# A change to a kernel

A Trainium2 kernel in raw Bass. Each change is traced through the code before it is run; then its result is given, and at the end why.

## The inputs

The reference program's inputs, by name, type and shape:

~~~text
L0_attn_inputs: float32 [32, 256, 128]
L0_attn_Wq: float32 [128, 64]
L0_attn_Wk: float32 [128, 64]
L0_attn_Wg1: float32 [128, 16]
L0_attn_Wg2: float32 [16, 64]
L0_attn_Wv: float32 [128, 128]
L0_attn_Wg: float32 [128, 128]
L0_attn_bg: float32 [128]
L0_attn_Wo: float32 [128, 128]
L0_ffn_gate_w: float32 [8, 128]
L0_ffn_w1: float32 [8, 128, 512]
L0_ffn_w2: float32 [8, 512, 128]
~~~

## The kernel

This version passes the check below. Parts that the changes do not touch are left out, as marked.

~~~python
from contextlib import ExitStack
import concourse.bass as bass
import numpy as np
from concourse import mybir
F32 = mybir.dt.float32
F32R = mybir.dt.float32r
BF16 = mybir.dt.bfloat16
I32 = mybir.dt.int32
U32 = mybir.dt.uint32
ALU = mybir.AluOpType
ACT = mybir.ActivationFunctionType
AX = mybir.AxisListType
P = 128
D = 128
H, DK, DV = 16, 4, 8
HK = H * DK
NB, L = 32, 256
TOKENS = NB * L
E, F = 8, 512
FT = F // P
EPS = 1e-5
GATE_NORM = 16.0
UNIT = 512
TL = UNIT // P
UNITS = TOKENS // UNIT
G = 4
TS = 256
ST = TS // P
TILES = (2 * TOKENS - E) // TS + E
REGION = TOKENS + TS
RB = 4
DUMP = E * REGION
ROW = D + 4
F_DEST, F_EXPERT, F_DW, F_W1 = D, D + 1, D + 2, D + 3
NOWHERE = 1.0e6
CG = 4
TT = TOKENS // P
GROUPS = TT // CG
RC = 4
class Step:
    def __init__(self, i, c, m=2):
        self.i, self.c, self.m = i, c, m
    def __add__(self, k):
        return Step(self.i, self.c + k, self.m)
    def __sub__(self, k):
        return Step(self.i, self.c - k, self.m)
    @property
    def n(self):
        return self.i * self.m + self.c
    def of(self, k):
        return self.c % k
    def turns(self, k):
        return self.i * (self.m // k) + self.c // k
    @property
    def par(self):
        return self.of(2)
    @property
    def half(self):
        return self.turns(2)
def wait(eng, sem, value):
    if isinstance(value, int) and value <= 0:
        return
    eng.wait_ge(sem, value)
def steps(eng, first, loop_from, loop_to, last, m, body):
    loop_to -= (loop_to - loop_from) % m
    for s in range(first, loop_from):
        body(Step(s // m, s % m, m), s)
    with eng.Fori(loop_from // m, loop_to // m) as i:
        for c in range(m):
            body(Step(i, c, m), None)
    for s in range(loop_to, last + 1):
        body(Step(s // m, s % m, m), s)
def has(s, k, count):
    return s is None or 0 <= s - k < count
SETUP = {"ident": P, "Wg1": 16, "Wv": D, "bg": 1}
OTHERS = {"center": G * P, "tri": 2 * P, "numbers": 4 * E, "Wo": D, "gate_w": E}
def build(nc, x, projections, setup, others, Wg2, w1, w2, out):
    with ExitStack() as ctx:
        def sb(name, shape, dt=F32):
            return ctx.enter_context(nc.sbuf_tensor(name, shape, dt))
        def sb_twice(name, rounded, shape):
            with nc.sbuf_tensor(name, shape, F32) as first:
                pass
            return first, sb(rounded, shape, F32R)
        def sem(name):
            return ctx.enter_context(nc.semaphore(name))
        rows = nc.dram_tensor("expert_rows", (DUMP + TS, ROW), F32).ap()
        ybuf = nc.dram_tensor("expert_out", (2 * TOKENS, D), F32).ap()
        ps = ctx.enter_context(nc.psum_tensor("ps", [P, 8, 512], F32))
        kbank, dbank, zbank, qbank = (ps[:, b, :] for b in range(4))
        vbank = (kbank, dbank, qbank, kbank)
        tbank, obank, wbank = ps[:, 4, :], ps[:, 5, :], ps[:, 6, :]
        lbank = ps[:, 7, 0:TL * E]
        pbank = ps[:, 7, 64:64 + TL * E]
        def columns(name, widths):
            whole, parts, at = sb(name, [P, sum(widths.values())]), [], 0
            for width in widths.values():
                parts.append(whole[:, at:at + width])
                at += width
            return whole, parts
        setup_c, (idn, wg1, wv_c, bgc) = columns("setup_c", SETUP)
        others_c, (cen, tri_f, iota_e, wo, gw) = columns("others_c", OTHERS)
        wv = wv_c.rearrange("p (g j h) -> p g j h", g=G, j=2)
        cen = cen.rearrange("p (g d) -> p g d", g=G)
        iota_e = iota_e.rearrange("p (n e) -> p n e", e=E)
        tri_b = sb("tri_b", [P, 2, P], BF16)
        WK, WQ, WG, WD, WV = range(5)
        wx = sb("wx", [P, WV + G, P])
        wxp = sb("wxp", [P, 2, WV + G, P], F32R)
        wg1t = sb("wg1t", [16, P])
        wg2 = sb("wg2", [16, HK])
        nbg = sb("nbg", [P, 1])
        eps = sb("eps", [P, 2])
        w1s, w1lo = sb_twice("w1s", "w1lo", [P, E, F])
        w1hi = sb("w1hi", [P, E, F], F32R)
        w2s = sb("w2s", [P, E, FT, D])
        xs = sb("xs", [P, 2, TL, D])
        xr = sb("xr", [P, 2, TL, D])
        xt = sb("xt", [P, 2, 2, UNIT], F32R)
        ks = sb("ks", [P, 2, UNIT])
        qs = sb("qs", [P, 2, UNIT])
        soft = sb("soft", [P, 2, UNIT])
        dec = sb("dec", [P, 2, UNIT])
        kv = sb("kv", [P, G, UNIT])
        state, stage_b = sb_twice("state", "stage_b", [P, 2, G, UNIT])
        gsig = sb("gsig", [P, UNIT])
        gate = sb("gate", [P, 2, UNIT])
        osq = sb("osq", [P, UNIT])
        hss = sb("hss", [P, TL * H])
        hln = sb("hln", [P, TL * H])
        hrs = sb("hrs", [P, TL * H])
        on = sb("on", [P, 2, UNIT])
        go = sb("go", [P, UNIT])
        st6 = sb("st6", [P, TL, 6])
        mv = sb("mv", [P, TL, 2])
        lln = sb("lln", [P, TL])
        lrs = sb("lrs", [P, TL])
        lsh = sb("lsh", [P, TL])
        ys = sb("ys", [P, 2, TL, ROW])
        yres = sb("yres", [P, TT, D])
        yt = sb("yt", [P, UNIT])
        m8 = sb("m8", [P, TL, 8])
        i8 = sb("i8", [P, TL, 8], U32)
        idf = sb("idf", [P, TL, 2])
        oneh = sb("oneh", [P, TL, 2, E])
        mask = sb("mask", [P, TL, E], BF16)
        msum = sb("msum", [P, E])
        carry = sb("carry", [P, E], BF16)
        wd = sb("wd", [P, TL])
        we = sb("we", [P, TL])
        we1 = sb("we1", [P, TL])
        w0 = sb("w0", [P, TL])
        w1f = sb("w1f", [P, TL])
        sbase = sb("sbase", [P, TL, E])
        sprod = sb("sprod", [P, TL, 2, E])
        slotf = sb("slotf", [P, TL * 2])
        slot = sb("slot", [P, 2, TL * 2], I32)
        dest_i = sb("dest_i", [P, TT], I32)
        dest = sb("dest", [P, TT])
        padrow = sb("padrow", [P, ST, ROW])
        iop_i = sb("iop_i", [P, 1], I32)
        iop = sb("iop", [P, 1])
        iot_i = sb("iot_i", [P, TILES], I32)
        iot = sb("iot", [P, TILES])
        padi = sb("padi", [P, E], I32)
        cnti = sb("cnti", [P, E], I32)
        cnts = sb("cnts", [P, E], I32)
        ntf = sb("ntf", [P, E])
        tend = sb("tend", [P, E])
        tstep = sb("tstep", [P, E])
        flat_kv = kv[:].rearrange("p g t -> p (g t)")
        tge, tgs = (flat_kv[:, k * TILES * E:(k + 1) * TILES * E].rearrange("p (t e) -> p t e", e=E) for k in range(2))
        texp = sb("texp", [P, TILES])
        trow = sb("trow", [P, TILES])
        row_i = sb("row_i", [P, TILES], I32)
        exp_i = sb("exp_i", [P, TILES], I32)
        xl = sb("xl", [P, RB, ST, ROW])
        xb = sb("xb", [P, 2, 2, TS], F32R)
        wb1 = stage_b[:, 1].rearrange("p (u a) f -> p u a f", u=2)
        hb = kv[:].rearrange("p (u a) (f t) -> p u (a f) t", u=2, f=2)
        yo = sb("yo", [P, RB, ST, D])
        fsel = sb("fsel", [P, ST])
        fwd = sb("fwd", [P, ST])
        fw = sb("fw", [P, RB, ST])
        fdst = sb("fdst", [P, RB, ST], I32)
        y0 = state[:, 0].rearrange("p r (t d) -> p r t d", d=D)
        y1 = state[:, 1].rearrange("p r (t d) -> p r t d", d=D)
        cs6 = sb("cs6", [P, CG, 6])
        cmv = sb("cmv", [P, 2, CG, 2])
        cln = sb("cln", [P, CG])
        crs = sb("crs", [P, 2, CG])
        csh = sb("csh", [P, 2, CG])
        const_in = sem("const_in")
        expert_in = sem("expert_in")
        dump_in = sem("dump_in")
        x_in = [sem("x_in0"), sem("x_in1")]
        xr_in = [sem("xr_in0"), sem("xr_in1")]
        setup_pool = sem("setup_pool")
        setup_dve = sem("setup_dve")
        nbg_sb = sem("nbg_sb")
        pool_passed, dve_passed = sem("pool_passed"), sem("dve_passed")
        wg1t_ps = sem("wg1t_ps")
        wdec_ps = sem("wdec_ps")
        xt_ps, xt_sb, xrest_sb = sem("xt_ps"), sem("xt_sb"), sem("xrest_sb")
        k_ps, d_ps, q_ps, z_ps, v_ps = (sem(s) for s in ("k_ps", "d_ps", "q_ps", "z_ps", "v_ps"))
        k_sb, q_sb = sem("k_sb"), sem("q_sb")
        abs_sb, sexp_sb, sln_sb, lsd_sb, lsz_sb, dec_sb, gsig_sb, gate_sb = (
            sem(s) for s in ("abs_sb", "sexp_sb", "sln_sb", "lsd_sb", "lsz_sb", "dec_sb", "gsig_sb", "gate_sb"))
        kv_sb, scan_sb, qst_sb = sem("kv_sb"), sem("scan_sb"), sem("qst_sb")
        o_ps, osq_sb, hss_sb, hln_sb, hrs_sb, on_sb = (
            sem(s) for s in ("o_ps", "osq_sb", "hss_sb", "hln_sb", "hrs_sb", "on_sb"))
        on_t, go_sb, wo_ps = sem("on_t"), sem("go_sb"), sem("wo_ps")
        lchain, lln_sb, lrs_sb, lsh_sb, y_sb = (
            sem(s) for s in ("lchain", "lln_sb", "lrs_sb", "lsh_sb", "y_sb"))
        w1hi_sb, w1lo_sb = sem("w1hi_sb"), sem("w1lo_sb")
        y_t, yt_sb, lg_ps, yres_sb = sem("y_t"), sem("yt_sb"), sem("lg_ps"), sem("yres_sb")
        rchain, mask_sb, wd_sb, we_sb, wchain = (
            sem(s) for s in ("rchain", "mask_sb", "wd_sb", "we_sb", "wchain"))
        carry_sb, pos_ps, schain, slot_sb, field_sb, ef_sb, dest_sb = (
            sem(s) for s in ("carry_sb", "pos_ps", "schain", "slot_sb", "field_sb", "ef_sb", "dest_sb"))
        scattered = [sem("scattered0"), sem("scattered1")]
        cnt_ps, tchain, pad_sb, table_sb, padded = (
            sem(s) for s in ("cnt_ps", "tchain", "pad_sb", "table_sb", "padded"))
        rows_in = [sem(f"rows_in{k}") for k in range(RB)]
        bx_ps, bx_sb, bw_sb = sem("bx_ps"), sem("bx_sb"), sem("bw_sb")
        h_ps, h_sb, yo_ps, yo_sb = (sem(s) for s in ("h_ps", "h_sb", "yo_ps", "yo_sb"))
        fchain, field_read = sem("fchain"), sem("field_read")
        returned = [sem(f"returned{k}") for k in range(RB)]
        y_in = [sem(f"y_in{k}") for k in range(RC)]
        ya_sb, yr_sb, cchain, cln_sb, crs_sb, csh_sb, co_sb, cl_sb = (
            sem(s) for s in ("ya_sb", "yr_sb", "cchain", "cln_sb", "crs_sb", "csh_sb", "co_sb", "cl_sb"))
        stored = sem("stored")
        CONSTS = [(setup_c[:], setup), (wg2[:], Wg2), (wx[:, WK:WG + 1, :], projections), (others_c[:], others)]
        SA = (0, 4, UNITS - 2, UNITS + 1, 2)
        SB = (0, 4, TILES - 1, TILES + 1, RB)
        SC = (0, 4, GROUPS, GROUPS - 1, RC)
        block = ctx.enter_context(nc.Block())
        def settle(eng):
            eng.sem_inc(pool_passed if eng is nc.gpsimd else dve_passed, 1)
        @block.sync
        def _(sp):
            def load_x(s, k):
                if not has(k, 0, UNITS):
                    return
                wait(sp, xt_ps, s.n - 1)
                sp.dma_start(xs[:, s.par], x[bass.ds(s.n, 1)].rearrange("u p t d -> (u p) t d")
                             ).then_inc(x_in[s.par], 16)
            def load_xr(s, k):
                if not has(k, 0, UNITS):
                    return
                wait(sp, wo_ps, s.n - 1)
                sp.dma_start(xr[:, s.par], x[bass.ds(s.n, 1)].rearrange("u p t d -> (u p) t d")
                             ).then_inc(xr_in[s.par], 16)
            load_x(Step(0, 0), 0)
            for dst, src in CONSTS:
                sp.dma_start(dst, src).then_inc(const_in, 16)
            load_x(Step(0, 1), 1)
            load_xr(Step(0, 0), 0)
            load_xr(Step(0, 1), 1)
            sp.dma_start(w1s[:], w1.rearrange("e d f -> d e f")).then_inc(expert_in, 16)
            for e in range(E):
                sp.dma_start(w2s[:, e], w2[e].rearrange("(t p) d -> p t d", p=P)).then_inc(expert_in, 16)
            sp.wait_ge(setup_pool, 4)
            sp.dma_start(rows[DUMP:DUMP + TS, :].rearrange("(t p) d -> p t d", p=P), padrow[:]).then_inc(dump_in, 16)
            def body(s, k):
                load_x(s, k)
                load_xr(s, k)
            steps(sp, 2, 2, UNITS, UNITS - 1, 2, body)
            sp.wait_ge(pad_sb, 1)
            for e in range(E):
                at = sp.value_load(padi[0:1, e:e + 1], min_val=0, max_val=DUMP - TS)
                sp.dma_start(rows[bass.ds(at, TS), :].rearrange("(t p) d -> p t d", p=P),
                             padrow[:]).then_inc(padded, 16)
            for q in scattered:
                sp.wait_ge(q, UNITS // 2 * TL * 2 * 16)
            sp.wait_ge(padded, 16 * E)
            sp.wait_ge(dump_in, 16)
            sp.wait_ge(table_sb, 2)
            def load_rows(s, k):
                if not has(k, 0, TILES):
                    return
                wait(sp, bx_ps, s.n - RB + 1)
                wait(sp, field_read, s.n - RB + 1)
                at = sp.value_load(row_i[0:1, bass.ds(s.n, 1)], min_val=0, max_val=DUMP)
                sp.dma_start(xl[:, s.of(RB)], rows[bass.ds(at, TS), :].rearrange("(t p) d -> p t d", p=P)
                             ).then_inc(rows_in[s.of(RB)], 16)
            steps(sp, 0, 4, TILES, TILES - 1, RB, load_rows)
            for r, q in enumerate(returned):
                sp.wait_ge(q, len(range(r, TILES, RB)) * ST * 16)
            yv = ybuf.rearrange("(c p t) d -> c p (t d)", c=2, p=P)
            def load_y(s, k):
                if has(k, 0, GROUPS):
                    wait(sp, yr_sb, s.n - RC + 1)
                    for c, buf in enumerate((y0, y1)):
                        sp.dma_start(buf[:, s.of(RC)].rearrange("p t d -> p (t d)"),
                                     yv[c, :, bass.ds(s.n * (CG * D), CG * D)]).then_inc(y_in[s.of(RC)], 16)
            steps(sp, 0, 4, GROUPS, GROUPS - 1, RC, load_y)
        @block.gpsimd
        def _(pool):
            nc.gpsimd.memset(padrow[:, :, 0:D], 0.0).then_inc(setup_pool, 1)
            nc.gpsimd.memset(padrow[:, :, F_DW:ROW], 0.0).then_inc(setup_pool, 1)
            nc.gpsimd.memset(padrow[:, :, F_DEST:F_DEST + 1], NOWHERE).then_inc(setup_pool, 1)
            nc.gpsimd.memset(padrow[:, :, F_EXPERT:F_EXPERT + 1], -1.0).then_inc(setup_pool, 1)
            nc.gpsimd.iota(iop_i[:], [[0, 1]], base=0, channel_multiplier=1).then_inc(setup_pool, 1)
            nc.gpsimd.iota(iot_i[:], [[1, TILES]], base=0, channel_multiplier=0).then_inc(setup_pool, 1)
            nc.gpsimd.iota(dest_i[:], [[1, TT]], base=TOKENS, channel_multiplier=TT).then_inc(setup_pool, 1)
            def products(s, k):
                if not has(k, 0, UNITS):
                    return
                pool.wait_ge(q_sb, s.n + 1)
                for g in range(G):
                    pool.wait_ge(scan_sb, s.n * G + g + 1)
                    nc.gpsimd.tensor_tensor(state[:, s.par, g], qs[:, s.par], state[:, s.par, g],
                                            ALU.mult).then_inc(qst_sb, 1)
            def scatter(s, k):
                if not has(k, 0, UNITS):
                    return
                pool.wait_ge(y_sb, (s.n + 1) * TL)
                pool.wait_ge(field_sb, (s.n + 1) * 2)
                pool.wait_ge(ef_sb, s.n + 1)
                pool.wait_ge(dest_sb, s.n + 1)
                pool.wait_ge(slot_sb, s.n + 1)
                settle(pool)
                for t in range(TL):
                    for c in range(2):
                        m = 2 * t + c
                        pool.indirect_dma_start(
                            out=rows, out_offset=bass.IndirectOffsetOnAxis(ap=slot[:, s.par, m:m + 1], axis=0),
                            in_=ys[:, s.par, t, :], in_offset=None).then_inc(scattered[s.par], 16)
            def body(s, k):
                products(s, k)
                scatter(s - 2, None if k is None else k - 2)
            steps(pool, *SA, body)
            def give_back(s, k):
                if not has(k, 2, TILES):
                    return
                s = s - 2
                pool.wait_ge(yo_sb, (s.n + 1) * ST)
                settle(pool)
                for t in range(ST):
                    pool.indirect_dma_start(
                        out=ybuf, out_offset=bass.IndirectOffsetOnAxis(ap=fdst[:, s.of(RB), t:t + 1], axis=0),
                        in_=yo[:, s.of(RB), t, :], in_offset=None, bounds_check=2 * TOKENS - 1,
                        oob_is_err=False).then_inc(returned[s.of(RB)], 16)
            steps(pool, *SB, give_back)
            def add_up(s, k):
                if not has(k, 0, GROUPS):
                    return
                pool.wait_ge(y_in[s.of(RC)], (s.turns(RC) + 1) * 32)
                nc.gpsimd.tensor_tensor(y0[:, s.of(RC)], y0[:, s.of(RC)], y1[:, s.of(RC)], ALU.add
                                        ).then_inc(ya_sb, 1)
            steps(pool, *SC, add_up)
        @block.scalar
        def _(act):
            nc.scalar.preload_act_table_set("natural_log_exp_and_others")
            act.wait_ge(const_in, 16 * len(CONSTS))
            nc.scalar.activation(nbg[:], bgc, ACT.Copy, scale=-1.0).then_inc(nbg_sb, 1)
            act.wait_ge(nbg_sb, 1)
            act.wait_ge(setup_dve, 12 + G)
            def copy_xt(s, k):
                if has(k, 0, UNITS):
                    act.wait_ge(xt_ps, s.n + 1)
                    wait(act, v_ps, (s.n - 1) * G)
                    nc.scalar.activation(xt[:, s.par, 0], tbank, ACT.Copy).then_inc(xt_sb, 1)
            def softplus_in(s, k):
                if not has(k, 0, UNITS):
                    return
                act.wait_ge(d_ps, s.n + 1)
                wait(act, dec_sb, s.n)
                nc.scalar.activation(soft[:, 0], dbank, ACT.Abs).then_inc(abs_sb, 1)
                act.wait_ge(z_ps, s.n + 1)
                wait(act, gsig_sb, s.n)
                nc.scalar.activation(soft[:, 1], zbank, ACT.Abs, bias=bgc).then_inc(abs_sb, 1)
            def softplus(s, k):
                if not has(k, 0, UNITS):
                    return
                act.wait_ge(abs_sb, s.n * 2 + 2)
                nc.scalar.activation(soft[:], soft[:], ACT.Exp, scale=-1.0).then_inc(sexp_sb, 1)
                act.wait_ge(sexp_sb, s.n + 1)
                nc.scalar.activation(soft[:], soft[:], ACT.Ln, bias=1.0).then_inc(sln_sb, 1)
            def copy_k(s, k):
                if has(k, 0, UNITS):
                    act.wait_ge(k_ps, s.n + 1)
                    wait(act, kv_sb, (s.n - 1) * G)
                    nc.scalar.activation(ks[:, s.par], kbank, ACT.Copy, scale=DK ** -0.5).then_inc(k_sb, 1)
            def decay_exp(s, k):
                if not has(k, 0, UNITS):
                    return
                act.wait_ge(lsd_sb, s.n + 1)
                wait(act, scan_sb, (s.n - 1) * G)
                nc.scalar.activation(dec[:, s.par].rearrange("p (b l) -> p b l", l=L)[:, :, 1:],
                                     soft[:, 0].rearrange("p (b l) -> p b l", l=L)[:, :, 1:],
                                     ACT.Exp, scale=1.0 / GATE_NORM).then_inc(dec_sb, 1)
            def gate_exp(s, k):
                if has(k, 0, UNITS):
                    act.wait_ge(lsz_sb, s.n + 1)
                    wait(act, gate_sb, s.n)
                    nc.scalar.activation(gsig[:], soft[:, 1], ACT.Exp, bias=bgc).then_inc(gsig_sb, 1)
            def copy_q(s, k):
                if has(k, 0, UNITS):
                    act.wait_ge(q_ps, s.n + 1)
                    wait(act, qst_sb, (s.n - 1) * G)
                    nc.scalar.activation(qs[:, s.par], qbank, ACT.Copy).then_inc(q_sb, 1)
            def square(s, k):
                if has(k, 0, UNITS):
                    act.wait_ge(o_ps, s.n + 1)
                    wait(act, on_sb, s.n)
                    nc.scalar.activation(osq[:], obank, ACT.Square).then_inc(osq_sb, 1)
            def root(src, tmp, dst, bias, tmp_sb, dst_sb, n):
                nc.scalar.activation(tmp, src, ACT.Ln, bias=bias).then_inc(tmp_sb, 1)
                act.wait_ge(tmp_sb, n + 1)
                nc.scalar.activation(dst, tmp, ACT.Exp, scale=-0.5).then_inc(dst_sb, 1)
            def head_root(s, k):
                if has(k, 0, UNITS):
                    act.wait_ge(hss_sb, s.n + 1)
                    wait(act, on_sb, s.n)
                    root(hss[:], hln[:], hrs[:], eps[:, 1:2], hln_sb, hrs_sb, s.n)
            def layer_root(s, k):
                if has(k, 0, UNITS):
                    act.wait_ge(lchain, (s.n + 1) * 8)
                    wait(act, y_sb, s.n * TL)
                    root(mv[:, :, 1], lln[:], lrs[:], eps[:, 0:1], lln_sb, lrs_sb, s.n)
            def layer_apply(s, k):
                if not has(k, 0, UNITS):
                    return
                act.wait_ge(lsh_sb, s.n + 1)
                if k is None or k >= 2:
                    act.wait_ge(scattered[s.par], s.half * (TL * 2 * 16))
                    act.wait_ge(yres_sb, s.n - 1)
                    act.wait_ge(y_t, s.n - 1)
                for t in range(TL):
                    nc.scalar.activation(ys[:, s.par, t, 0:D], wbank[:, t * D:(t + 1) * D], ACT.Identity,
                                         bias=lsh[:, t:t + 1], scale=lrs[:, t:t + 1]).then_inc(y_sb, 1)
            def split_lead():
                act.wait_ge(expert_in, 16 * (1 + E))
                for e in range(0, E, 2):
                    nc.scalar.activation(w1hi[:, e:e + 2, :], w1s[:, e:e + 2, :], ACT.Copy).then_inc(w1hi_sb, 1)
            def copy_yt(s, k):
                if has(k, 0, UNITS):
                    act.wait_ge(y_t, s.n + 1)
                    wait(act, lg_ps, s.n)
                    nc.scalar.activation(yt[:], tbank, ACT.Copy).then_inc(yt_sb, 1)
            def keep_y(s, k):
                if has(k, 0, UNITS):
                    act.wait_ge(y_sb, (s.n + 1) * TL)
                    nc.scalar.activation(yres[:, bass.ds(s.n * TL, TL), :], ys[:, s.par, :, 0:D],
                                         ACT.Copy).then_inc(yres_sb, 1)
            def weight_exp(s, k):
                if has(k, 0, UNITS):
                    act.wait_ge(wd_sb, s.n + 1)
                    wait(act, field_sb, s.n * 2)
                    nc.scalar.activation(we[:], wd[:], ACT.Exp).then_inc(we_sb, 1)
            def row_fields(s, k):
                if not has(k, 0, UNITS):
                    return
                act.wait_ge(rchain, s.n * 11 + 9)
                if k is None or k >= 2:
                    act.wait_ge(scattered[s.par], s.half * (TL * 2 * 16))
                nc.scalar.activation(ys[:, s.par, :, F_DEST], dest[:, bass.ds(s.n * TL, TL)], ACT.Copy
                                     ).then_inc(dest_sb, 1)
                nc.scalar.activation(ys[:, s.par, :, F_EXPERT], idf[:, :, 0], ACT.Copy).then_inc(ef_sb, 1)
            for stage in (copy_xt, copy_k, softplus_in, copy_q, softplus):
                stage(Step(0, 0), 0)
            def body(s, k):
                k1, k2, kn = (None,) * 3 if k is None else (k - 1, k - 2, k + 1)
                decay_exp(s, k)
                layer_apply(s - 2, k2)
                square(s - 1, k1)
                copy_yt(s - 2, k2)
                gate_exp(s, k)
                head_root(s - 1, k1)
                copy_xt(s + 1, kn)
                keep_y(s - 2, k2)
                copy_k(s + 1, kn)
                softplus_in(s + 1, kn)
                weight_exp(s - 2, k2)
                copy_q(s + 1, kn)
                row_fields(s - 2, k2)
                if k == UNITS:
                    split_lead()
                softplus(s + 1, kn)
                layer_root(s - 1, k1)
            steps(act, *SA, body)
            nc.scalar.preload_act_table(ACT.Silu)
            def silu(s, k):
                if not has(k, 0, TILES):
                    return
                for b in range(2):
                    act.wait_ge(h_ps, s.n * 2 + b + 1)
                    if b == 0:
                        wait(act, yo_ps, s.n - 1)
                    nc.scalar.activation(hb[:, s.par, 2 * b:2 * b + 2, :].rearrange("p f t -> p (f t)"),
                                         ps[:, 2 * s.par + b, :], ACT.Silu).then_inc(h_sb, 1)
            def weigh(s, k):
                if not has(k, 0, TILES):
                    return
                act.wait_ge(yo_ps, s.n + 1)
                act.wait_ge(fchain, (s.n + 1) * 3)
                act.wait_ge(field_read, s.n + 1)
                wait(act, returned[s.of(RB)], s.turns(RB) * (ST * 16))
                for t in range(ST):
                    nc.scalar.activation(yo[:, s.of(RB), t, :], ps[:, 5 + s.par, t * D:(t + 1) * D], ACT.Copy,
                                         scale=fw[:, s.of(RB), t:t + 1]).then_inc(yo_sb, 1)
            def bodyb(s, k):
                weigh(s - 2, None if k is None else k - 2)
                silu(s, k)
            steps(act, *SB, bodyb)
            ov = out.rearrange("(t p) d -> p t d", p=P)
            nc.scalar.preload_act_table_set("natural_log_exp_and_others")
            def final_root(s, k):
                if has(k, 0, GROUPS):
                    act.wait_ge(cchain, (s.n + 1) * (2 * CG))
                    wait(act, co_sb, (s.n - 1) * (CG - 1))
                    wait(act, crs_sb, s.n)
                    root(cmv[:, s.par, :, 1], cln[:], crs[:, s.par], eps[:, 0:1], cln_sb, crs_sb, s.n)
            def final_apply(s, k):
                if has(k, 0, GROUPS):
                    act.wait_ge(csh_sb, s.n + 1)
                    for t in range(CG - 1):
                        row = yres[:, bass.ds(s.n * CG + t, 1), :].rearrange("p a d -> p (a d)")
                        nc.scalar.activation(row, row, ACT.Identity, bias=csh[:, s.par, t:t + 1],
                                             scale=crs[:, s.par, t:t + 1]).then_inc(co_sb, 1)
            def store(s, k):
                if has(k, 0, GROUPS):
                    act.wait_ge(co_sb, (s.n + 1) * (CG - 1))
                    act.wait_ge(cl_sb, s.n + 1)
                    act.dma_start(ov[:, bass.ds(s.n * CG, CG), :], yres[:, bass.ds(s.n * CG, CG), :]
                                  ).then_inc(stored, 16)
            def bodyc(s, k):
                k1, k2 = (None, None) if k is None else (k - 1, k - 2)
                final_root(s, k)
                final_apply(s - 1, k1)
                store(s - 1, k1)
            steps(act, 0, 4, GROUPS, GROUPS, RC, bodyc)
            act.wait_ge(stored, GROUPS * 16)
        @block.tensor
        def _(pe):
            pe.wait_ge(const_in, 16 * len(CONSTS))
            def turn(bank, src, tiles, done):
                for t in range(tiles):
                    mm = nc.tensor.transpose(bank[:, t * P:(t + 1) * P], src(t), idn)
                mm.then_inc(done, 1)
            def turn_x(s, k):
                if has(k, 0, UNITS):
                    pe.wait_ge(x_in[s.par], (s.half + 1) * 16)
                    wait(pe, yt_sb, s.n - 2)
                    turn(tbank, lambda t: xs[:, s.par, t, :], TL, xt_ps)
            PARTS = ((0, 0), (1, 0), (0, 1))
            def project(s, bank, w, done):
                for m, (a, b) in enumerate(PARTS):
                    if done is k_ps and m == 2:
                        pe.wait_ge(xrest_sb, s.n + 1)
                    mm = nc.tensor.matmul(bank, wxp[:, a, w, :], xt[:, s.par, b], start=(m == 0), stop=(m == 2))
                mm.then_inc(done, 1)
            def keys(s, k):
                if has(k, 0, UNITS):
                    pe.wait_ge(xt_sb, s.n + 1)
                    wait(pe, kv_sb, s.n * G)
                    project(s, kbank, WK, k_ps)
            def decays(s, k):
                if has(k, 0, UNITS):
                    wait(pe, kv_sb, (s.n - 1) * G + 2)
                    project(s, dbank, WD, d_ps)
            def queries(s, k):
                if has(k, 0, UNITS):
                    wait(pe, kv_sb, (s.n - 1) * G + 3)
                    project(s, qbank, WQ, q_ps)
            def gate_inputs(s, k):
                if has(k, 0, UNITS):
                    wait(pe, gate_sb, s.n)
                    project(s, zbank, WG, z_ps)
            def values(s, k, g):
                if has(k, 0, UNITS):
                    free = (k_sb, lsd_sb, q_sb, kv_sb)[g]
                    pe.wait_ge(free, s.n * G + 1 if g == 3 else s.n + 1)
                    project(s, vbank[g], WV + g, v_ps)
            def heads(s, k):
                if not has(k, 0, UNITS):
                    return
                pe.wait_ge(qst_sb, (s.n + 1) * G)
                wait(pe, on_sb, s.n)
                for t in range(TL):
                    for g in range(G):
                        mm = nc.tensor.matmul(obank[:, t * P:(t + 1) * P], state[:, s.par, g, t * P:(t + 1) * P],
                                              cen[:, g, :], start=(g == 0), stop=(g == G - 1))
                mm.then_inc(o_ps, 1)
            def turn_o(s, k):
                if has(k, 0, UNITS):
                    pe.wait_ge(on_sb, s.n + 1)
                    wait(pe, yt_sb, s.n)
                    wait(pe, xrest_sb, s.n + 3 if k is None else min(s.n + 3, UNITS))
                    turn(tbank, lambda t: on[:, s.par, t * P:(t + 1) * P], TL, on_t)
            def residual(s, k):
                if has(k, 0, UNITS):
                    pe.wait_ge(xr_in[s.par], (s.half + 1) * 16)
                    wait(pe, y_sb, s.n * TL)
                    nc.tensor.matmul(wbank, idn, xr[:, s.par].rearrange("p t d -> p (t d)"),
                                     start=True, stop=False)
            def project_o(s, k):
                if not has(k, 0, UNITS):
                    return
                pe.wait_ge(go_sb, s.n + 1)
                for t in range(TL):
                    mm = nc.tensor.matmul(wbank[:, t * P:(t + 1) * P], go[:, t * P:(t + 1) * P], wo,
                                          start=False, stop=(t == TL - 1))
                mm.then_inc(wo_ps, 1)
            def turn_y(s, k):
                if has(k, 0, UNITS):
                    pe.wait_ge(y_sb, (s.n + 1) * TL)
                    pe.wait_ge(go_sb, s.n + 1)
                    turn(tbank, lambda t: ys[:, s.par, t, 0:D], TL, y_t)
            def logits(s, k):
                if not has(k, 0, UNITS):
                    return
                pe.wait_ge(yt_sb, s.n + 1)
                wait(pe, schain, s.n * 3)
                for t in range(TL):
                    mm = nc.tensor.matmul(lbank[:, t * E:(t + 1) * E], yt[:, t * P:(t + 1) * P], gw,
                                          start=True, stop=True)
                mm.then_inc(lg_ps, 1)
            def positions(s, k):
                if not has(k, 0, UNITS):
# ... lines 623 to 642 left out
            def body(s, k):
# ... lines 644 to 659 left out
                heads(s, k)
            steps(pe, *SA, body)
            pe.wait_ge(carry_sb, UNITS + 1)
            nc.tensor.matmul(obank[:, 0:E], tri_b[:, 1, :], carry[:], start=True, stop=True).then_inc(cnt_ps, 1)
            def turn_rows(s, k):
                if has(k, 0, TILES):
                    pe.wait_ge(rows_in[s.of(RB)], (s.turns(RB) + 1) * 16)
                    wait(pe, bx_sb, (s.n - 1) * 2)
                    turn(ps[:, 4 + 3 * s.par, :], lambda t: xl[:, s.of(RB), t, 0:D], ST, bx_ps)
# ... lines 669 to 696 left out
            def bodyb(s, k):
                k1, k2, kn = (None,) * 3 if k is None else (k - 1, k - 2, k + 1)
                turn_rows(s + 1, kn)
                hidden(s, k)
                outputs(s - 1, k1)
            steps(pe, *SB, bodyb)
        @block.vector
        def _(dve):
# ... lines 705 to 729 left out
            def log_sigmoid_d(s, k):
                if has(k, 0, UNITS):
                    dve.wait_ge(sln_sb, s.n + 1)
                    v.scalar_tensor_tensor(out=soft[:, 0], in0=dbank, scalar=0.0, in1=soft[:, 0], op0=ALU.min,
                                           op1=ALU.subtract).then_inc(lsd_sb, 1)
            def log_sigmoid_z(s, k):
                if has(k, 0, UNITS):
                    v.scalar_tensor_tensor(out=soft[:, 1], in0=zbank, scalar=nbg[:], in1=soft[:, 1], op0=ALU.min,
                                           op1=ALU.subtract).then_inc(lsz_sb, 1)
            def split_x(s, k):
                if has(k, 0, UNITS):
                    dve.wait_ge(xt_sb, s.n + 1)
                    v.tensor_tensor(xt[:, s.par, 1], tbank, xt[:, s.par, 0].bitcast(F32), ALU.subtract
                                    ).then_inc(xrest_sb, 1)
            def split_rest():
                for n, e in enumerate(range(0, E, 2)):
                    dve.wait_ge(w1hi_sb, n + 1)
                    v.tensor_tensor(w1lo[:, e:e + 2, :], w1s[:, e:e + 2, :], w1hi[:, e:e + 2, :].bitcast(F32),
                                    ALU.subtract).then_inc(w1lo_sb, 1)
            def keys_values(s, k, g):
                if has(k, 0, UNITS):
                    if g == 0:
                        dve.wait_ge(k_sb, s.n + 1)
                    dve.wait_ge(v_ps, s.n * G + g + 1)
                    wait(dve, scan_sb, (s.n - 1) * G + g + 1)
                    v.tensor_tensor(kv[:, g], vbank[g], ks[:, s.par], ALU.mult).then_inc(kv_sb, 1)
            def scan(s, k, g):
                if has(k, 0, UNITS):
                    dve.wait_ge(kv_sb, s.n * G + g + 1)
                    dve.wait_ge(dec_sb, s.n + 1)
                    wait(dve, o_ps, s.n - 1)
                    v.tensor_tensor_scan(state[:, s.par, g], dec[:, s.par], kv[:, g], 0.0,
                                         ALU.mult, ALU.add).then_inc(scan_sb, 1)
            def gates(s, k):
                if not has(k, 0, UNITS):
                    return
                dve.wait_ge(gsig_sb, s.n + 1)
                v.scalar_tensor_tensor(out=gate[:, s.par], in0=zbank, scalar=bgc, in1=gsig[:], op0=ALU.add,
                                       op1=ALU.mult).then_inc(gate_sb, 1)
            def head_sum(s, k):
                if has(k, 0, UNITS):
                    dve.wait_ge(osq_sb, s.n + 1)
                    wait(dve, hln_sb, s.n)
                    v.tensor_reduce(hss[:], osq[:].rearrange("p (h e) -> p h e", e=DV), AX.X, ALU.add
                                    ).then_inc(hss_sb, 1)
            def head_apply(s, k):
                if has(k, 0, UNITS):
                    dve.wait_ge(hrs_sb, s.n + 1)
                    wait(dve, on_t, s.n - 1)
                    v.scalar_tensor_tensor(out=on[:, s.par].rearrange("p (h e) -> p h e", e=DV),
                                           in0=obank.rearrange("p (h e) -> p h e", e=DV), scalar=DV ** 0.5,
                                           in1=hrs[:].unsqueeze(2).to_broadcast([P, TL * H, DV]),
                                           op0=ALU.mult, op1=ALU.mult).then_inc(on_sb, 1)
            def apply_gate(s, k):
                if has(k, 0, UNITS):
                    dve.wait_ge(on_t, s.n + 1)
                    dve.wait_ge(gate_sb, s.n + 1)
                    wait(dve, wo_ps, s.n)
                    v.tensor_tensor(go[:], tbank, gate[:, s.par], ALU.mult).then_inc(go_sb, 1)
            def layer_stats(s, k):
                if not has(k, 0, UNITS):
                    return
                dve.wait_ge(wo_ps, s.n + 1)
                for t in range(TL):
                    v.bn_stats(st6[:, t, :], wbank[:, t * D:(t + 1) * D]).then_inc(lchain, 1)
                dve.wait_ge(lchain, s.n * 8 + TL)
                settle(dve)
                for t in range(TL):
                    v.bn_aggr(mv[:, t, :], st6[:, t, :]).then_inc(lchain, 1)
            def layer_shift(s, k):
                if has(k, 0, UNITS):
                    dve.wait_ge(lrs_sb, s.n + 1)
                    wait(dve, y_sb, s.n * TL)
                    v.scalar_tensor_tensor(out=lsh[:], in0=mv[:, :, 0], scalar=-1.0, in1=lrs[:],
                                           op0=ALU.mult, op1=ALU.mult).then_inc(lsh_sb, 1)
            def top_logits(s, k):
                if not has(k, 0, UNITS):
                    return
                dve.wait_ge(lg_ps, s.n + 1)
                settle(dve)
                for t in range(TL):
                    v.max(m8[:, t, :], lbank[:, t * E:(t + 1) * E]).then_inc(rchain, 1)
            def top_experts(s, k):
                if not has(k, 0, UNITS):
                    return
                dve.wait_ge(rchain, s.n * 11 + TL)
                settle(dve)
                for t in range(TL):
                    v.max_index(i8[:, t, :], m8[:, t, :], lbank[:, t * E:(t + 1) * E]).then_inc(rchain, 1)
                wait(dve, we_sb, s.n)
                v.tensor_tensor(wd[:], m8[:, :, 1], m8[:, :, 0], ALU.subtract).then_inc(wd_sb, 1)
            def expert_numbers(s, k):
                if not has(k, 0, UNITS):
                    return
                dve.wait_ge(rchain, s.n * 11 + 8)
                wait(dve, ef_sb, s.n)
                v.tensor_copy(idf[:], i8[:, :, 0:2]).then_inc(rchain, 1)
            def one_hots(s, k):
                if not has(k, 0, UNITS):
                    return
                dve.wait_ge(rchain, s.n * 11 + 9)
                v.tensor_tensor(oneh[:].rearrange("p t c e -> p (t c) e"),
                                iota_e[:, 0:1, :].to_broadcast([P, TL * 2, E]),
                                idf[:].rearrange("p t c -> p (t c)").unsqueeze(2).to_broadcast([P, TL * 2, E]),
                                ALU.is_equal).then_inc(rchain, 1)
            def masks(s, k):
                if not has(k, 0, UNITS):
                    return
                dve.wait_ge(rchain, s.n * 11 + 10)
                wait(dve, pos_ps, s.n)
                v.tensor_tensor(mask[:], oneh[:, :, 0, :], oneh[:, :, 1, :], ALU.add).then_inc(mask_sb, 1)
            def mask_sums(s, k):
                if not has(k, 0, UNITS):
                    return
                dve.wait_ge(mask_sb, s.n + 1)
                v.tensor_reduce(msum[:], mask[:].rearrange("p t e -> p e t"), AX.X, ALU.add).then_inc(rchain, 1)
# ... lines 846 to 874 left out
            def body(s, k):
# ... lines 876 to 901 left out
                layer_stats(s - 1, k1)
            steps(dve, *SA, body)
            n = [0]
            def link(ins):
                n[0] += 1
                ins.then_inc(tchain, 1)
                dve.wait_ge(tchain, n[0])
            def over_t(a):
                return a.unsqueeze(1).to_broadcast([P, TILES, E])
            def over_e(a):
                return a.unsqueeze(2).to_broadcast([P, TILES, E])
# ... lines 913 to 924 left out
            link(v.tensor_reduce(trow[:], tgs[:], AX.X, ALU.add))
            link(v.scalar_tensor_tensor(out=trow[:], in0=iot[:], scalar=float(TS), in1=trow[:], op0=ALU.mult,
                                        op1=ALU.add))
            v.tensor_scalar(row_i[:], trow[:], float(DUMP), None, ALU.min).then_inc(table_sb, 1)
            v.tensor_scalar(exp_i[:], texp[:], float(E - 1), None, ALU.min).then_inc(table_sb, 1)
            dve.wait_ge(table_sb, 2)
            dve.wait_ge(w1lo_sb, E // 2)
            def copy_weights(s, k):
                if not has(k, 0, TILES):
                    return
                e = dve.value_load(exp_i[0:1, bass.ds(s.n, 1)], min_val=0, max_val=E - 1)
                wait(dve, h_ps, (s.n - 1) * 2)
                v.tensor_copy(wb1[:, s.par, 0, :], w1hi[:, bass.ds(e, 1), :].rearrange("p a f -> p (a f)"))
                v.tensor_copy(wb1[:, s.par, 1, :], w1lo[:, bass.ds(e, 1), :].rearrange("p a f -> p (a f)")
                              ).then_inc(bw_sb, 1)
            def split_rows(s, k):
                if not has(k, 0, TILES):
                    return
                bank = ps[:, 4 + 3 * s.par, 0:TS]
                dve.wait_ge(bx_ps, s.n + 1)
                wait(dve, h_ps, (s.n - 1) * 2)
                v.tensor_copy(xb[:, s.par, 0, :], bank).then_inc(bx_sb, 1)
                dve.wait_ge(bx_sb, s.n * 2 + 1)
                v.tensor_tensor(xb[:, s.par, 1, :], bank, xb[:, s.par, 0, :].bitcast(F32), ALU.subtract
                                ).then_inc(bx_sb, 1)
            def fields(s, k):
                if not has(k, 0, TILES):
                    return
                dve.wait_ge(rows_in[s.of(RB)], (s.turns(RB) + 1) * 16)
                wait(dve, field_read, s.n)
                v.tensor_scalar(fsel[:], xl[:, s.of(RB), :, F_EXPERT], texp[:, bass.ds(s.n, 1)], None, ALU.is_equal
                                ).then_inc(fchain, 1)
                dve.wait_ge(fchain, s.n * 3 + 1)
                v.tensor_tensor(fwd[:], fsel[:], xl[:, s.of(RB), :, F_DW], ALU.mult).then_inc(fchain, 1)
                dve.wait_ge(fchain, s.n * 3 + 2)
                wait(dve, yo_sb, (s.n - RB + 1) * ST)
                wait(dve, returned[s.of(RB)], s.turns(RB) * (ST * 16))
                v.tensor_tensor(fw[:, s.of(RB)], fwd[:], xl[:, s.of(RB), :, F_W1], ALU.add).then_inc(fchain, 1)
                v.scalar_tensor_tensor(out=fdst[:, s.of(RB)], in0=fsel[:], scalar=-float(TOKENS),
                                       in1=xl[:, s.of(RB), :, F_DEST], op0=ALU.mult, op1=ALU.add
                                       ).then_inc(field_read, 1)
            copy_weights(Step(0, 0, RB), 0)
            split_rows(Step(0, 0, RB), 0)
            def bodyb(s, k):
                kn = None if k is None else k + 1
                split_rows(s + 1, kn)
                copy_weights(s + 1, kn)
                fields(s, k)
            steps(dve, *SB, bodyb)
            def final_add(s, k):
                if has(k, 0, GROUPS):
                    dve.wait_ge(ya_sb, s.n + 1)
                    group = yres[:, bass.ds(s.n * CG, CG), :]
                    v.tensor_tensor(group, group, y0[:, s.of(RC)], ALU.add).then_inc(yr_sb, 1)
            def final_stats(s, k):
                if not has(k, 0, GROUPS):
                    return
                dve.wait_ge(yr_sb, s.n + 1)
                wait(dve, cchain, s.n * (2 * CG))
                settle(dve)
                for t in range(CG):
                    v.bn_stats(cs6[:, t, :], yres[:, bass.ds(s.n * CG + t, 1), :].rearrange("p a d -> p (a d)")
                               ).then_inc(cchain, 1)
            def final_aggr(s, k):
                if not has(k, 0, GROUPS):
                    return
                dve.wait_ge(cchain, s.n * (2 * CG) + CG)
                wait(dve, crs_sb, s.n - 1)
                wait(dve, csh_sb, s.n - 1)
                settle(dve)
                for t in range(CG):
                    v.bn_aggr(cmv[:, s.par, t, :], cs6[:, t, :]).then_inc(cchain, 1)
            def final_shift(s, k):
                if not has(k, 0, GROUPS):
                    return
                dve.wait_ge(crs_sb, s.n + 1)
                wait(dve, co_sb, (s.n - 1) * (CG - 1))
                v.scalar_tensor_tensor(out=csh[:, s.par], in0=cmv[:, s.par, :, 0], scalar=-1.0, in1=crs[:, s.par],
                                       op0=ALU.mult, op1=ALU.mult).then_inc(csh_sb, 1)
                last = yres[:, bass.ds(s.n * CG + CG - 1, 1), :].rearrange("p a d -> p (a d)")
                v.tensor_scalar(last, last, cmv[:, s.par, CG - 1, 0:1], crs[:, s.par, CG - 1:CG],
                                ALU.subtract, ALU.mult).then_inc(cl_sb, 1)
            def bodyc(s, k):
                k1, k2 = (None, None) if k is None else (k - 1, k - 2)
                final_add(s, k)
                final_stats(s - 1, k1)
                final_shift(s - 2, k2)
                final_aggr(s - 1, k1)
            steps(dve, 0, 4, GROUPS, GROUPS + 1, RC, bodyc)
_OUT = (TOKENS, D)
def kernel(L0_attn_inputs, L0_attn_Wq, L0_attn_Wk, L0_attn_Wg1, L0_attn_Wg2, L0_attn_Wv, L0_attn_Wg, L0_attn_bg,
           L0_attn_Wo, L0_ffn_gate_w, L0_ffn_w1, L0_ffn_w2):
    import concourse.bacc as _bacc
    from concourse.bass_utils import run_bass_kernel_spmd as _run
    f32 = np.float32
    arrays = {
        "x": np.ascontiguousarray(np.asarray(L0_attn_inputs).reshape(UNITS, TL, P, D).transpose(0, 2, 1, 3)),
        "Wg2": np.ascontiguousarray(L0_attn_Wg2),
        "w1": np.ascontiguousarray(L0_ffn_w1),
        "w2": np.ascontiguousarray(L0_ffn_w2),
    }
    head_of_row = np.tile(np.repeat(np.arange(H), DK), 2)
    j_of_row = np.repeat(np.arange(2), HK)
    head_of_col, dv_of_col = np.repeat(np.arange(H), DV), np.tile(np.arange(DV), H)
    same_head = head_of_row[:, None, None] == head_of_col[None, None, :]
    same_dv = (2 * np.arange(G)[None, :, None] + j_of_row[:, None, None]) == dv_of_col[None, None, :]
    center = (same_head * (same_dv - 1.0 / DV)).astype(f32)
    triangle = np.stack([np.triu(np.ones((P, P), f32), 1), np.ones((P, P), f32)], 1)
    steps_ = np.where(np.arange(E) < E - 1, REGION, 2 * DUMP)
    numbers = np.broadcast_to(np.stack([np.arange(E), np.arange(E) * REGION, np.ones(E), steps_]).astype(f32),
                              (P, 4, E))
    def beside(widths, *parts):
        parts = [np.asarray(a).reshape(P, n) for a, n in zip(parts, widths.values(), strict=True)]
        return np.ascontiguousarray(np.concatenate(parts, 1))
    Wk, Wq = np.asarray(L0_attn_Wk), np.asarray(L0_attn_Wq)
    arrays["projections"] = np.ascontiguousarray(np.stack(
        [np.concatenate([Wk, Wk], 1), np.concatenate([Wq, Wq], 1), np.asarray(L0_attn_Wg)], 1))
    arrays["setup"] = beside(SETUP, np.eye(P, dtype=f32), L0_attn_Wg1,
                             np.asarray(L0_attn_Wv).reshape(D, H, G, 2).transpose(0, 2, 3, 1), L0_attn_bg)
    arrays["others"] = beside(OTHERS, center, triangle, numbers, L0_attn_Wo, np.asarray(L0_ffn_gate_w).T)
    nc = _bacc.Bacc("TRN2", target_bir_lowering=False, num_devices=1)
    aps = {n: nc.dram_tensor(n, a.shape, mybir.dt.from_np(a.dtype), kind="ExternalInput").ap()
           for n, a in arrays.items()}
    out = nc.dram_tensor("out", _OUT, F32, kind="ExternalOutput").ap()
    build(nc, out=out, **aps)
    r = _run(nc, [arrays], core_ids=[0])
    return r.results[0]["out"].reshape(np.asarray(L0_attn_inputs).shape)
~~~

## The check

Each version is built for the chip and then run in the instruction-level simulator with its race detector on. The run must end, and the outputs must be finite and agree with the reference within bounds. A version can fail by a data race, a semaphore race, a deadlock, NaN or inf, wrong values, a read of memory that it has not written, or a refusal by the build. The simulator fills memory that was never written with NaN and refuses most reads of bytes that still belong to an earlier tile.

## Change 1, to the kernel above

~~~diff
--- before.py
+++ after.py
@@ -272,7 +272,7 @@
                 sp.dma_start(rows[bass.ds(at, TS), :].rearrange("(t p) d -> p t d", p=P),
                              padrow[:]).then_inc(padded, 16)
             for q in scattered:
-                sp.wait_ge(q, UNITS // 2 * TL * 2 * 16)
+                sp.wait_ge(q, (UNITS // 2 - 1) * TL * 2 * 16)
             sp.wait_ge(padded, 16 * E)
             sp.wait_ge(dump_in, 16)
             sp.wait_ge(table_sb, 2)
~~~

### Trace

1. One hunk, in the `sync` block, in the loop `for q in scattered`. The wait on `scattered[0]` and `scattered[1]` goes from `UNITS // 2 * TL * 2 * 16` to `(UNITS // 2 - 1) * TL * 2 * 16`. It touches these two semaphores and, behind them, the DRAM tensor `rows`, which `load_rows` reads afterwards. No buffer, shape or operand changes.

2. The numbers. TOKENS = 32 * 256 = 8192, UNIT = 512, UNITS = 16, TL = 4. Each unit issues TL * 2 = 8 indirect DMAs, each with `.then_inc(scattered[s.par], 16)`, so 128 per unit. Each parity has 8 units, total 1024. The old wait is 8 * 128 = 1024; the new one is 7 * 128 = 896. The wait for the last unit of each parity, units 14 and 15, is dropped: 16 scatters of 128 rows each.

3. Is 896 met only by the first seven units of a parity? The scatter of unit 14 is issued on `pool` after waits for `y_sb`, `field_sb`, `ef_sb`, `dest_sb`, `slot_sb`. `layer_apply` of unit 14 on `act` waits `scattered[s.par]` at `s.half * 128` = 7 * 128 = 896 before it writes `ys[:, 0]`. The unit 14 scatters wait on `y_sb` at 15 * 4, which comes after that write. So 896 is reached exactly by units 0 to 12 of parity 0 before any increment of unit 14, and likewise for parity 1. No mixing of increments makes the value ambiguous; the wait value is an already used one.

4. Does another wait on `sp` before `load_rows` imply the unit 14 and 15 scatters landed? The candidates are `padded`, `dump_in`, `table_sb`, `pad_sb`.
`padded` counts the pad DMAs of `sp` itself, 16 * 8 = 128, and `dump_in` the dump write. Neither depends on the pool queue.
`pad_sb` and `table_sb` come from `dve`, after `steps(dve, *SA, body)`. The printed table work stems from the count matmul, gated by `pe.wait_ge(carry_sb, UNITS + 1)`. That requires masks and positions of unit 15, which do not follow its scatter. Some lines of the vector block are left out (846 to 874, 876 to 901, 913 to 924), so a wait on `scattered` there is possible in principle.

5. Would an engine write force such a wait? `field_sb` writes to `ys[:, s.par, :, F_DW]` and F_W1 would need the previous scatter of that parity, as `row_fields` does with `s.half * 128`; for unit 15 that is 896, for unit 14 also 896. `slot[:, s.par]` is likewise reused after two units. No buffer reuse calls for 1024, because no later unit writes `ys` or `slot`. No printed line waits for 1024 anywhere else.

6. Could program order elsewhere cover it? `give_back` on `pool` comes after the scatters on the same queue, yet it depends on rows already loaded, so it is later than the first read. The Trainium skill, on DMA engines, states that two DMAs on the same engine are not ordered and that the completion semaphore is the ordering available; here the writer is on the GpSimd queue and the reader on the SP queue.

7. The reads. `load_rows` at tile 0 has `wait(sp, bx_ps, s.n - RB + 1)` with value -3, skipped, and `field_read` likewise. It reads `rows[bass.ds(at, TS), :]` with `at` from `row_i`, a runtime address spanning expert regions. The writes of unit 14 and 15 go through `slot` to the rows of `rows` that it names at run time. Every populated expert's last tiles hold the rows of these units, as positions increase with the unit.

8. Is the gap real in time? The table chain follows unit 15's masks through several serial vector links, and the pads wait for `pad_sb`, then take their own DMA latency. The pool scatters for unit 15 start once its slots and fields are ready. So in time they may well land first, and the values may come out right. The question is then whether a detector flags absence of order rather than a bad value. Tile 0 has no chain from the last scatters' completion to this load, so the write to `rows` and the read are unordered on the printed lines, whatever the simulated times.

9. Do the pad writes also collide? The pads and scatters stand as before, with neither ordered differently, so they add nothing new.

10. Weighing. The semaphore values stay unambiguous, every wait can still be met, so no hang. Wrong values need the late scatter to lose in time. The missing order between the DRAM writes of units 14 and 15 and `load_rows` holds on every schedule. The forecast is a data race on `rows`.

Verdict before the run: it fails with a data race (chance of passing: 8 in 100).

### Result

The version failed with a data race.

~~~text
RaceCondition: Single-core race (core 0)
READ(expert_rows) without proper synchronization with prior op WRITE(expert_rows) that updates scattered0 to 912, but this READ only waited on scattered0 >= 896. Both are SDMA packets (numbered per (queue, engine) ring, over the whole run, in the order their producers registered them): prior is packet #112 on SWDGE queue 0 (qPoolDynamic) engine 3; current is packets on HWDGE queue of SP (qSPDynamicHW) engines 0,1,2,3,4,5,6,7,8,9,10,11,12,13,14,15 (#60 on engine 0): different DMA queues, and nothing but a waited semaphore orders packets across queues. Remedy: wait the earlier DMA's semaphore be [cut]
Prior Instruction I-810 :  PL DMACopy out=[dt.float32@expert_rows_set:[[132, 67840], [1, 132]]] in=[dt.float32@ys_set:[[1056, 128], [1, 132]], dt.int32@slot_set:[[16, 128], [1, 1]], R[Pool_last_index_808]] queue=qPoolDynamic mode=Copy oob_is_err=True cce_op=AluOpType.bypass single_packet=False ant_dge_precooked=False  update:S[scattered0]+=16
Current Instruction I-350 :  SP DMACopy out=[dt.float32@xl_set+528:[[1056, 128], [132, 2], [1, 132]], R64[SP_bcreg0_lo:SP_bcreg0_hi]] in=[dt.float32@expert_rows_set:R[SP_tmp_348][[132, 128], [16896, 2], [1, 132]], R64[SP_bcreg0_lo:SP_bcreg0_hi]] queue=qSPDynamicHW mode=Copy oob_is_err=True cce_op=AluOpType.bypass single_packet=False ant_dge_precooked=True  update:S[rows_in2]+=16
~~~

## Why change 1 failed

Another version passed the same check. Against the failing version:

~~~diff
--- before.py
+++ after.py
@@ -36,7 +36,7 @@
 CG = 4
 TT = TOKENS // P
 GROUPS = TT // CG
-RC = 4
+RC = 8
 class Step:
     def __init__(self, i, c, m=2):
         self.i, self.c, self.m = i, c, m
@@ -183,8 +183,8 @@
         fwd = sb("fwd", [P, ST])
         fw = sb("fw", [P, RB, ST])
         fdst = sb("fdst", [P, RB, ST], I32)
-        y0 = state[:, 0].rearrange("p r (t d) -> p r t d", d=D)
-        y1 = state[:, 1].rearrange("p r (t d) -> p r t d", d=D)
+        y0 = state[:].rearrange("p u g (t d) -> p (u g) t d", d=D)
+        y1 = w1s[:].rearrange("p r (t d) -> p r t d", d=D)
         cs6 = sb("cs6", [P, CG, 6])
         cmv = sb("cmv", [P, 2, CG, 2])
         cln = sb("cln", [P, CG])
@@ -233,7 +233,7 @@
         CONSTS = [(setup_c[:], setup), (wg2[:], Wg2), (wx[:, WK:WG + 1, :], projections), (others_c[:], others)]
         SA = (0, 4, UNITS - 2, UNITS + 1, 2)
         SB = (0, 4, TILES - 1, TILES + 1, RB)
-        SC = (0, 4, GROUPS, GROUPS - 1, RC)
+        SC = (0, RC, GROUPS, GROUPS - 1, RC)
         block = ctx.enter_context(nc.Block())
         def settle(eng):
             eng.sem_inc(pool_passed if eng is nc.gpsimd else dve_passed, 1)
@@ -272,7 +272,7 @@
                 sp.dma_start(rows[bass.ds(at, TS), :].rearrange("(t p) d -> p t d", p=P),
                              padrow[:]).then_inc(padded, 16)
             for q in scattered:
-                sp.wait_ge(q, (UNITS // 2 - 1) * TL * 2 * 16)
+                sp.wait_ge(q, UNITS // 2 * TL * 2 * 16)
             sp.wait_ge(padded, 16 * E)
             sp.wait_ge(dump_in, 16)
             sp.wait_ge(table_sb, 2)
@@ -294,7 +294,7 @@
                     for c, buf in enumerate((y0, y1)):
                         sp.dma_start(buf[:, s.of(RC)].rearrange("p t d -> p (t d)"),
                                      yv[c, :, bass.ds(s.n * (CG * D), CG * D)]).then_inc(y_in[s.of(RC)], 16)
-            steps(sp, 0, 4, GROUPS, GROUPS - 1, RC, load_y)
+            steps(sp, 0, RC, GROUPS, GROUPS - 1, RC, load_y)
         @block.gpsimd
         def _(pool):
             nc.gpsimd.memset(padrow[:, :, 0:D], 0.0).then_inc(setup_pool, 1)
@@ -531,7 +531,7 @@
                 final_root(s, k)
                 final_apply(s - 1, k1)
                 store(s - 1, k1)
-            steps(act, 0, 4, GROUPS, GROUPS, RC, bodyc)
+            steps(act, 0, 4, GROUPS, GROUPS, 4, bodyc)
             act.wait_ge(stored, GROUPS * 16)
         @block.tensor
         def _(pe):
@@ -1010,7 +1010,7 @@
                 final_stats(s - 1, k1)
                 final_shift(s - 2, k2)
                 final_aggr(s - 1, k1)
-            steps(dve, 0, 4, GROUPS, GROUPS + 1, RC, bodyc)
+            steps(dve, 0, RC, GROUPS, GROUPS + 1, RC, bodyc)
 _OUT = (TOKENS, D)
 def kernel(L0_attn_inputs, L0_attn_Wq, L0_attn_Wk, L0_attn_Wg1, L0_attn_Wg2, L0_attn_Wv, L0_attn_Wg, L0_attn_bg,
            L0_attn_Wo, L0_ffn_gate_w, L0_ffn_w1, L0_ffn_w2):
~~~

Each parity of `scattered` receives 8 units of 8 scatters at 16, which is 1024. The line `sp.wait_ge(q, (UNITS // 2 - 1) * TL * 2 * 16)` asks for 896, which is units 0 to 12 on `scattered[0]`. The first scatter of unit 14 raises `scattered0` to 912, the value in the message, and `load_rows` on the SP queue had waited only for 896. The read is I-350. It fills `xl_set+528`, element 528 of 4 * 264, so slot 2, matching `rows_in2`. Which trip it was is not printed. The other waits there (`padded`, `dump_in`, `table_sb`) count pads and table work, not scatters.

The rule is in the message ("nothing but a waited semaphore orders packets across queues"). The Trainium skill on DMA engines agrees: nothing orders DMAs across the 16 engines, and the full completion count is what says the data landed.

The repair's `sp.wait_ge(q, UNITS // 2 * TL * 2 * 16)` puts back 1024 for both parities, which cures the race. The message reports `scattered0` only; unit 15 on `scattered1` is open by the same arithmetic. A chip would be exposed too: a row loaded before its scatter lands is stale, and its token's expert output is lost or wrong. Timing may often hide that (not run).

The trace in hindsight. The forecast was right, by the right cause. Step 2 decided it (1024 against 896, units 14 and 15 dropped), with steps 6 and 7 supplying the two queues and the read.

Step 4 is false in "Neither depends on the pool queue": the dump write is issued after `sp.wait_ge(setup_pool, 4)`, and pool memsets raise `setup_pool`. That covers no scatter.

Step 7 overclaims in "Every populated expert's last tiles hold the rows of these units": an expert need not be chosen by units 14 or 15. Step 8 argues from tile 0; the reported load fills slot 2.

The counts of steps 2, 3 and 5 recompute. Steps 4 and 5 leaned partly on left-out vector lines; the result settles that no hidden wait covers the read.

To carry over. When a wait on a DMA completion count is lowered, multiply out all increments the semaphore receives and list which DMAs fall beyond the new value. Then look for any other wait on the reading queue that covers those DMAs.
